# A change to a kernel

A Trainium2 kernel in raw Bass. Each change is traced through the code before it is run; then its result is given, and at the end why.

## The inputs

From the reference program:

~~~python
kernel_name = 'mk_seq_postln_d1_jaxref_r8_22b9d2'
_drawn_inputs = setup_inputs
def setup_inputs(seed: int=0):
    np.random.seed(seed)
    _w = jnp.asarray
    def _L0_attn_setup():
        import jax, jax.numpy as jnp
        import numpy as np
        B, S, E, H = (8, 128, 128, 16)
        EPS = 0.001
        key = jax.random.key(seed)
        ks = jax.random.split(key, 5)
        x = jax.random.normal(ks[0], (B, S, E), dtype=jnp.float32)
        Wq = jax.random.normal(ks[1], (E, E), dtype=jnp.float32) * 0.02
        Wk = jax.random.normal(ks[2], (E, E), dtype=jnp.float32) * 0.02
        Wv = jax.random.normal(ks[3], (E, E), dtype=jnp.float32) * 0.02
        rel_table = jax.random.normal(ks[4], (2 * S - 1, H), dtype=jnp.float32) * 0.02
        gamma = jnp.ones((E,), dtype=jnp.float32)
        beta = jnp.zeros((E,), dtype=jnp.float32)
        return {'x': x, 'Wq': Wq, 'Wk': Wk, 'Wv': Wv, 'rel_table': rel_table, 'gamma': gamma, 'beta': beta}
    _L0_attn_in = _L0_attn_setup()
    def _L0_ffn_setup():
        import jax, jax.numpy as jnp
        import numpy as np
        TOP_K = 4
        key = jax.random.key(seed)
        ks = jax.random.split(key, 5)
        B, T, D = (2, 128, 128)
        P, PD = (32, 32)
        return {'x': jax.random.normal(ks[0], (B, T, D), dtype=jnp.float32), 'hasher_w': jax.random.normal(ks[1], (PD, D), dtype=jnp.float32) * 0.03, 'keys': jax.random.normal(ks[2], (P, PD), dtype=jnp.float32) * 0.1, 'values_down': jax.random.normal(ks[3], (P, D, PD), dtype=jnp.float32) * 0.01, 'values_up': jax.random.normal(ks[4], (P, PD, D), dtype=jnp.float32) * 0.01, 'scale': jnp.full((1,), 0.1, dtype=jnp.float32)}
    _L0_ffn_in = _L0_ffn_setup()
    _d = {'L0_attn_x': _L0_attn_in['x'], 'L0_attn_Wq': _L0_attn_in['Wq'], 'L0_attn_Wk': _L0_attn_in['Wk'], 'L0_attn_Wv': _L0_attn_in['Wv'], 'L0_attn_rel_table': _L0_attn_in['rel_table'], 'L0_attn_gamma': _L0_attn_in['gamma'], 'L0_attn_beta': _L0_attn_in['beta'], 'L0_ffn_hasher_w': _L0_ffn_in['hasher_w'], 'L0_ffn_keys': _L0_ffn_in['keys'], 'L0_ffn_values_down': _L0_ffn_in['values_down'], 'L0_ffn_values_up': _L0_ffn_in['values_up'], 'L0_ffn_scale': _L0_ffn_in['scale']}
    _x0 = _d['L0_attn_x']
    _d['L0_attn_x'] = jax.random.normal(jax.random.fold_in(jax.random.key(seed), 1), (4, 512, 128), dtype=_x0.dtype)
    del _x0
    return _d
def setup_inputs(seed=0):
    import zlib
    import numpy as np
    out = dict(_drawn_inputs(seed))
    spreads = {'L0_attn_gamma': (1.0, 0.2), 'L0_attn_beta': (0.0, 0.1)}
    factors = {'L0_attn_Wq': 8.0,
     'L0_attn_Wk': 8.0,
     'L0_ffn_hasher_w': 42.005,
     'L0_ffn_keys': 41.407,
     'L0_ffn_values_down': 44.173,
     'L0_ffn_values_up': 40.714}
    for name, (base, spread) in spreads.items():
        noise = np.random.default_rng([zlib.crc32(name.encode()), seed]).standard_normal(out[name].shape)
        drawn = base * np.exp(spread * noise) if base else spread * noise
        out[name] = jnp.asarray(drawn.astype(out[name].dtype))
    for name, factor in factors.items():
        out[name] = (out[name] * factor).astype(out[name].dtype)
    return out
~~~

## The kernel

This version passes the check below. Parts that the changes do not touch are left out, as marked.

~~~python
import concourse.bass as bass
from concourse import mybir
from contextlib import ExitStack
def bass_postln_attention_product_key_ffn(nc, x, w_q, w_k, w_v, rel_table, gamma, beta,
                                          hasher_w, keys, values_down, values_up, ffn_scale, out):
    F32, BF16 = mybir.dt.float32, mybir.dt.bfloat16
    ALU, ACT, AX = mybir.AluOpType, mybir.ActivationFunctionType, mybir.AxisListType
    B, S, E = x.shape
    H = rel_table.shape[1]
    D = E // H
    P = 128
    C = S // P
    J = 4
    G = H // J
    U = G * C
    NE, PD = keys.shape
# ... lines 17 to 19 left out
    TOPK = 4
    PARTS = 3
    TERMS = PARTS * PARTS * D
    SHIFT_ROW = 96
# ... lines 24 to 30 left out
    TILE = 32
# ... lines 32 to 35 left out
    CG = sum(constant_from((g + 1) * J - 1) == 0 for g in range(G))
# ... lines 37 to 40 left out
    with ctx:
        def sb(name, shape, dt=F32):
            return ctx.enter_context(nc.sbuf_tensor(name, shape, dt))
        def pb(name, shape, dt=F32):
            return ctx.enter_context(nc.psum_tensor(name, shape, dt))
        def sem(name):
            return ctx.enter_context(nc.semaphore(name))
        ident, ident_bf = sb("ident", [P, P]), sb("ident_bf", [P, P], BF16)
# ... lines 49 to 58 left out
        x_sb = sb("x_sb", [P, B, C, E])
        parts = sb("parts", [P, B, 2, PARTS, S], BF16)
        resid = sb("resid", [P, 2, 2, S])
# ... lines 62 to 67 stand in the diff
        shift_rows = sb("shift_rows", [PARTS * J * C, P], BF16)
        probs = sb("probs", [P, 2, J, S])
        o_sb = sb("o_sb", [P, S])
# ... lines 71 to 73 left out
        bias_v = sb("bias_v", [P, C, H, B, D])
# ... lines 75 to 80 left out
        sim, top, taken = sb("sim", [P, C, NE + 8 - TOPK]), sb("top", [P, C, 8]), sb("taken", [P, C, 8])
# ... lines 82 to 85 left out
        w_parts, w_t = sb("w_parts", [P, C, PARTS, NE], BF16), sb("w_t", [PARTS * NE, S], BF16)
        spread = sb("spread", [PARTS * NE, FJ, NJ, PD], BF16)
# ... lines 88 to 91 left out
        st_ps = pb("st_ps", [P, 3, S])
        sm_ps = pb("sm_ps", [P, 2, S])
        ov_ps = pb("ov_ps", [P, S])
        mi_ps = pb("mi_ps", [P, S])
        si_ps = pb("si_ps", [P, S])
# ... lines 97 to 102 stand in the diff
        proj_loaded = [sem(f"proj_loaded{n}") for n in "qkv"]
        rel_written, rel_loaded = sem("rel_written"), sem("rel_loaded")
        keys_loaded, experts_loaded = sem("keys_loaded"), sem("experts_loaded")
        x_turned, xt_copied, qk_made, v_made = sem("x_turned"), sem("xt_copied"), sem("qk_made"), sem("v_made")
        high_made, resid_made, v_copied = sem("high_made"), sem("resid_made"), sem("v_copied")
        first_mid, first_split, mid_made, low_made = sem("first_mid"), sem("first_split"), sem("mid_made"), sem("low_made")
        last_copied, last_resid = sem("last_copied"), sem("last_resid")
        first_written = [sem(f"first_written_{n}") for n in "qk"]
        parts_written = [sem(f"parts_written{b}") for b in range(B)]
        stack_loaded = [sem(f"stack_loaded{g}") for g in range(G)]
        shift_loaded = [sem(f"shift_loaded{g}") for g in range(G)]
        table_mm, table_copied = sem("table_mm"), sem("table_copied")
        bias_mm, bias_copied, bias_turned, bias_kept = (
            sem("bias_mm"), sem("bias_copied"), sem("bias_turned"), sem("bias_kept"))
        scores_ready, probs_ready, pv_done = sem("scores_ready"), sem("probs_ready"), sem("pv_done")
        sm_ready, max_ready = sem("sm_ready"), sem("max_ready")
        shift_chain, shift_split = sem("shift_chain"), sem("shift_split")
        v_ready, o_copied, rsum_ready = sem("v_ready"), sem("o_copied"), sem("rsum_ready")
        xb_ready = sem("xb_ready")
        misc_ready, misc_done, hidden_made = sem("misc_ready"), sem("misc_done"), sem("hidden_made")
        side_ready, side_done = sem("side_ready"), sem("side_done")
        dve_step, pool_step, act_step = sem("dve_step"), sem("pool_step"), sem("act_step")
        spread_made, w_split, w_chain = sem("spread_made"), sem("w_split"), sem("w_chain")
        tail_spread, tail_copied = sem("tail_spread"), sem("tail_copied")
        tail_made, late_step, late_pool = sem("tail_made"), sem("late_step"), sem("late_pool")
        tail_down, tail_normed = sem("tail_down"), sem("tail_normed")
        tail_up, tail_y, half_made = sem("tail_up"), sem("tail_y"), sem("half_made")
        half_turned = sem("half_turned")
        tail_stats, tail_mv, tail_eps, tail_rstd = (
            sem("tail_stats"), sem("tail_mv"), sem("tail_eps"), sem("tail_rstd"))
        weighed, tail_weighed = sem("weighed"), sem("tail_weighed")
        y_made, y_stored = sem("y_made"), sem("y_stored")
        def maxima_of(t, u, more):
            if t == 0:
                first, last = (EARLY + v * C + sum(x < v for x in FIRST_EXTRA) for v in (u, u + 1))
                return [divmod(k, C) for k in range(first, last) if more or k < U * C]
            return [(u + LEAD, c) for c in range(C) if more or u + LEAD < U]
        JOBS = {0: (["up0"], ["o1"]), 1: ([], ["up1"]), 2: (["shift1", "up2"], []), 3: ([], ["up3"]),
                4: (["up4"], ["up5", "up6"]), 5: ([], ["x1t"]), 6: (["shift2"], ["sim"]), 7: ([], ["down0"]),
# ... lines 142 to 148 stand in the diff
        LAST_JOBS = {0: (["up0"], ["o1"]), 2: (["up1", "shift1"], ["up2"]), 3: (["up3"], []), 4: (["up4"], []),
                     5: (["up5"], ["x1t"]), 6: (["shift2"], ["sim", "up6"]), 7: ([], ["up7", "down0"]),
                     8: ([], ["down1"]), 9: (["shift3", "o0"], ["down2"]), 10: ([], ["down3"]),
                     11: ([], ["wt", "down4"]), 12: (["w0"], ["down5", "w1"]), 13: (["w2"], ["down6", "w3"]),
                     14: (["w4"], ["w5"]), 15: (["shift0", "w6"], ["down7", "w7"])}
        TAIL_JOBS = {0: (["o1"], [f"up{j}" for j in range(FJ)]), 5: ([], ["x1t"]), 6: (["sim"], []), 11: ([], ["wt"])}
        OWN = ("shift0", "shift1", "shift2", "shift3", "o0")
        SPREAD = tuple(f"w{j}" for j in range(FJ))
        SIDE = ("o0", "wt", f"up{FJ - 1}") + SPREAD
        SHIFT_AFTER, NORM_AFTER = 2, 3
# ... lines 159 to 165 stand in the diff
        def after_at(at, n=1):
            k = at[0] * C + at[1] + n
            return k // C, k % C
# ... lines 169 to 230 left out
        def dve_at(f, name):
            names = LATE_STEPS if name in LATE_STEPS else DVE_STEPS
            if f == B - 1:
                return f * len(names) + DVE_STEPS[DVE_STEPS.index("top"):].index(name) + 1
# ... lines 235 to 244 left out
                return (B - 2) * len(LATE_POOL) + (LATE_POOL_TAIL.index(name) + 1)
            return f * len(POOL_STEPS) + ((POOL_TAIL if f == B - 1 else POOL_STEPS).index(name) + 1)
        ACT_TAIL = ["tanh0", "sexp"] + [f"tanh{j}" for j in TAIL_DOWN[1:]]
# ... lines 248 to 258 stand in the diff
            return st_ps[:, g - CG, :], (ov_ps[:, :] if g == CG else st_ps[:, 2, :])
        def split_count(b, a):
            return 2 * (b - 1) + a + 1
        def is0(t):
            return t == 0
# ... lines 264 to 272 left out
        def _(sp):
            def load_queries(t, g):
                src = bass.AP(parts_dram.tensor, t * 2 * PARTS * D * H * S + g * J * S,
                              [[H * S, PARTS * D], [0, PARTS], [1, J * S]])
                sp.dma_start(q_stack[0:TERMS, g * J:(g + 1) * J, :], src).then_inc(stack_loaded[g], 16)
            def load_keys(t, g):
                src = bass.AP(parts_dram.tensor, (t * 2 + 1) * PARTS * D * H * S + g * J * S,
                              [[H * S, PARTS * D], [1, J * S]])
                for i in range(PARTS):
                    sp.dma_start(k_stack[i * PARTS * D:(i + 1) * PARTS * D, g * J:(g + 1) * J, :], src) \
                      .then_inc(stack_loaded[g], 16)
            def load_slice(t, g):
# ... lines 285 to 290 stand in the diff
                sp.wait_ge(misc_done, shift_job(t, g, is_kept))
                sp.dma_start(q_stack[SHIFT_ROW:SHIFT_ROW + PARTS, g * J:(g + 1) * J, :]
                             .rearrange("i h (c q) -> i (h c) q", c=C), shift_rows[:, :]).then_inc(shift_loaded[g], 16)
            sp.sem_inc(y_stored, 1)
            def load_x(b):
                sp.dma_start(x_sb[:, b], x[b].rearrange("(c p) e -> p c e", p=P)).then_inc(x_loaded[b], 16)
            load_x(0)
            load_x(1)
            sp.dma_start(wq_sb[:], w_q).then_inc(proj_loaded[0], 16)
            sp.dma_start(wk_sb[:], w_k).then_inc(proj_loaded[1], 16)
            load_x(2)
            load_x(3)
            sp.dma_start(wv_sb[:], w_v).then_inc(proj_loaded[2], 16)
            sp.dma_start(beta_sb[:], bass.AP(beta.tensor, 0, [[0, P], [1, E]])).then_inc(beta_loaded, 16)
            sp.wait_ge(rel_written, 32)
            sp.dma_start(rel_win[:], bass.AP(rel_dram.tensor, 0, [[H, P], [H * P, NWIN // P], [1, P]])) \
              .then_inc(rel_loaded, 16)
            def write_parts(b, *written):
                for i in range(PARTS):
                    for a in range(2):
                        if b:
                            sp.wait_ge(low_made, split_count(b, a))
                        else:
                            sp.wait_ge(*((high_made, a + 1), (first_mid, a + 1), (first_split, a + 1))[i])
                        rows = parts_dram[b, a].rearrange("(i d) h s -> i h d s" if a == 0 else "(d i) h s -> i h d s",
                                                          i=PARTS)
                        sp.dma_start(rows[i], parts[:, b, a, i]).then_inc(written[a % len(written)], 16)
            write_parts(0, *first_written)
# ... lines 319 to 328 stand in the diff
            sp.dma_start(scale_sb[:], bass.AP(ffn_scale.tensor, 0, [[0, P], [1, 1]])).then_inc(rows_loaded, 16)
            write_parts(1, parts_written[1])
            sp.dma_start(down_sb[:], values_down.rearrange("n d p -> d n p")).then_inc(experts_loaded, 16)
            sp.dma_start(up_sb[:], values_up.rearrange("(j n) p d -> (n p) j d", j=FJ)).then_inc(experts_loaded, 16)
            def round_(t, attention, experts, more, late):
                if attention:
                    if not is0(t):
                        load_slice(t, G - 1)
                    load_shift(t, 1)
                    for b in [1] if t == 0 else range(2, B) if t == 1 else []:
                        sp.wait_ge(parts_written[b], 2 * PARTS * 16)
# ... lines 340 to 342 left out
                    if is0(t):
# ... lines 344 to 356 left out
            def store(f):
                sp.wait_ge(y_made, f + 1)
                apart(sp)
                sp.dma_start(out[f].rearrange("(c p) e -> p c e", p=P), y_out[:]).then_inc(y_stored, 16)
            rounds(sp, round_)
            store(B - 2)
            sp.wait_ge(y_made, B)
            apart(sp)
            sp.dma_start(half_of(out[B - 1], 0), y_out[:, 0:C // 2]).then_inc(y_stored, 16)
            sp.wait_ge(y_stored, 16 * (B + 1) + 1)
        @block.gpsimd
        def _(pool):
            def split_shift(t, g):
                n, m = t * G + g, neg_max[:, g % 2, :]
                pool.wait_ge(max_ready, n * (J * C) + J * C)
                if not (is0(t) and g == 0):
                    pool.wait_ge(misc_ready, shift_job(t, g - 1, is_misc) if g else shift_job(t - 1, G - 1, is_misc))
                    apart(pool)
                nc.gpsimd.tensor_copy(shift_parts[:, 0, :], m).then_inc(shift_chain, 1)
                pool.wait_ge(shift_chain, n * 3 + 1)
                nc.gpsimd.tensor_sub(shift_res[:], m, shift_parts[:, 0, :]).then_inc(shift_chain, 1)
                pool.wait_ge(shift_chain, n * 3 + 2)
                apart(pool)
                nc.gpsimd.tensor_copy(shift_parts[:, 1, :], shift_res[:]).then_inc(shift_chain, 1)
                pool.wait_ge(shift_chain, n * 3 + 3)
                nc.gpsimd.tensor_sub(shift_parts[:, 2, :], shift_res[:], shift_parts[:, 1, :]).then_inc(shift_split, 1)
            def fetch_values(t, g):
                if not is0(t):
                    pool.wait_ge(pv_done, (t - 1) * U + C * (g + 1))
                    apart(pool)
                first = HALF_TILE * (g % 2)
                nc.gpsimd.tensor_copy(v_cur[:, :, g * J:(g + 1) * J, first:first + D],
                                      v_all[:, :, g * J:(g + 1) * J, t, :]).then_inc(v_ready, 1)
# ... lines 390 to 422 left out
            def low_parts(b):
                for a in range(2):
                    pool.wait_ge(mid_made, split_count(b, a))
                    nc.gpsimd.tensor_sub(parts[:, b, a, 2, :], resid[:, b % 2, a], parts[:, b, a, 1, :]) \
                        .then_inc(low_made, 1)
            nc.gpsimd.memset(ident[:], 0.0).then_inc(consts_made, 1)
# ... lines 429 to 433 left out
            nc.gpsimd.memset(k_stack[64:P].bitcast(F32), two_ones).then_inc(stack_set, 1)
            pool.wait_ge(stack_set, 1)
            nc.gpsimd.memset(v_cur[:], 0.0).then_inc(consts_made, 1)
            nc.gpsimd.memset(minus_half[:], -0.5).then_inc(consts_made, 1)
            nc.gpsimd.memset(sim[:, :, NE:], FILLER)
# ... lines 439 to 441 left out
            nc.gpsimd.tensor_copy(ident_bf[:], ident[:]).then_inc(consts_made, 1)
            for half in range(2):
                sums = v_cur[:].rearrange("p c (n k j) w -> p c n k j w", n=PAIRS, k=2)[:, :, :, half]
                last = HALF_TILE * half + D
                for n in range(PAIRS):
                    i = nc.gpsimd.memset(sums[:, :, n, :, last:last + 1], 1.0)
            i.then_inc(consts_made, 1)
            def add_beta(b):
# ... lines 450 to 464 stand in the diff
                if i:
                    pool.wait_ge(spread_made, i)
# ... lines 467 to 474 stand in the diff
            def round_(t, attention, experts, more, late):
                f = t - 1
                if attention and not is0(t):
                    fetch_values(t, G - 1)
                if experts and attention:
                    pool.wait_ge(misc_done, job(t, f"o{PAIRS - 1}", is_kept))
                    nc.gpsimd.tensor_tensor(z[:].rearrange("p c (h d) -> p c h d", d=D),
                                            attn[:].rearrange("p c (h d) -> p c h d", d=D),
                                            bias_v[:, :, :, f, :], ALU.add).then_inc(pool_step, 1)
                if attention:
                    split_shift(t, 1)
                if is0(t):
                    low_parts(B - 1)
                if experts:
                    norm(f, "a", EPS_ATTENTION, z[:], z[:]).then_inc(pool_step, 1)
                    pool.wait_ge(pool_step, pool_at(f, "ascale"))
                    nc.gpsimd.tensor_tensor(z[:], z[:], gamma_sb[:].unsqueeze(1).to_broadcast([P, C, E]),
# ... lines 492 to 500 stand in the diff
                    pool.wait_ge(dve_step, dve_at(f, "top"))
                    nc.gpsimd.tensor_tensor(sdiff[:], sim[:, :, 0:NE], top[:, :, 0:1].to_broadcast([P, C, NE]),
                                            ALU.subtract).then_inc(pool_step, 1)
                if attention:
                    if more:
                        fetch_values(t + 1, 1)
                    split_shift(t, 3)
# ... lines 508 to 512 left out
                if attention:
                    if more:
                        split_shift(t + 1, 0)
                        fetch_values(t + 1, 2)
# ... lines 517 to 540 left out
            pool.wait_ge(dve_step, dve_at(f, "top"))
# ... lines 542 to 556 left out
            half_rstd("c", 0, EPS_LN)
            half_rstd("c", 1, EPS_LN)
        @block.scalar
# ... lines 560 to 569 stand in the diff
            def high_part(b, a):
                act.wait_ge(qk_made, 2 * b + a + 1)
                copy(parts[:, b, a, 0, :], qk_bank(b, a)).then_inc(high_made, 1)
            def high_parts(b):
                for a in range(2):
                    high_part(b, a)
# ... lines 576 to 578 left out
            nc.scalar.dma_start(rel_dram[LAST + 1:, :], bass.AP(rel_table.tensor, LAST * H,
                                                                [[0, NWIN + P // H - LAST - 1], [1, H]])).then_inc(rel_written, 16)
            x_copy(0)
# ... lines 582 to 590 stand in the diff
            copy(rel_t[:], mi_ps[:, :]).then_inc(table_copied, 1)
            act.wait_ge(table_mm, 2)
            copy(keys_t[:], si_ps[0:PD, 0:NE]).then_inc(table_copied, 1)
            middle_parts(2)
            act.wait_ge(table_mm, 3)
            copy(sim_w[:], si_ps[:, 0:NE]).then_inc(table_copied, 1)
            def bias_copy(g):
                act.wait_ge(bias_mm, g - CG + 2)
                if g >= CG + 2:
                    act.wait_ge(bias_turned, g - CG - 1)
# ... lines 601 to 603 left out
                copy(turned[:, 0:n, :], made)
                copy(turned[:, n:, :], made[:, n - 1:n, :].to_broadcast([P, H - n, HPB])).then_inc(bias_copied, 1)
            def bias_keep(g):
                act.wait_ge(bias_turned, g - CG + 1)
                copy(bias_v[:, :, g * J:(g + 1) * J].rearrange("p c j b d -> p c (j b d)"),
                     bias_banks(g)[1].rearrange("p (c n) -> p c n", c=C)).then_inc(bias_kept, 1)
            def bias_spread():
                act.wait_ge(bias_mm, 1)
                n = CG * J * B * D
                copy(bias_v[:, :, 0:CG * J].rearrange("p c h b d -> p c (h b d)"),
                     st_ps[:, 2, 0:n].unsqueeze(1).to_broadcast([P, C, n])).then_inc(bias_kept, 1)
            def shift_copy(t, g):
                act.wait_ge(misc_ready, shift_job(t, g, is_misc))
                if not (is0(t) and g == 0):
                    act.wait_ge(shift_loaded[(g - 1) % G], 16 * (t if g == 0 else t + 1))
                copy(shift_rows[:, :], mi_bf[0:PARTS * J * C, 0:P]).then_inc(misc_done, 1)
# ... lines 620 to 624 left out
            def last_parts(a):
                act.wait_ge(qk_made, 2 * B - a)
                copy(parts[:, B - 1, a, 0, :], qk_bank(B - 1, a)).then_inc(high_made, 1)
                act.wait_ge(low_made, split_count(1, a))
                copy(resid[:, 1, a], qk_bank(B - 1, a)).then_inc(last_copied, 1)
# ... lines 630 to 639 left out
            def o_copy(t, n, in_round):
                act.wait_ge(pv_done, t * U + 2 * C * (n + 1))
# ... lines 642 to 645 left out
                copy(o_sb[:], ov_ps[:]).then_inc(o_copied, 1)
            def expert_copy(t, name):
                f = t - 1
                if name == "x1t":
                    act.wait_ge(misc_ready, job(t, name, is_misc))
                    copy(x1_t[:], mi_ps[:]).then_inc(misc_done, 1)
                    return
                if name == "sim":
                    act.wait_ge(misc_ready, job(t, name, is_misc))
                    copy(sim[:, :, 0:NE], mi_ps[:, 0:C * NE].rearrange("p (c n) -> p c n", c=C)).then_inc(misc_done, 1)
                    return
                if name == "wt":
                    act.wait_ge(side_ready, job(t, name, is_side))
                    copy(w_t[:], si_bf[0:PARTS * NE, 0:S]).then_inc(side_done, 1)
                elif name in SPREAD:
# ... lines 661 to 664 left out
                    copy(w_rows[:, j], si_ps[:]).then_inc(side_done, 1)
                else:
                    act.wait_ge(misc_ready, job(t, name, is_misc))
                    j = int(name[4:])
                    nc.scalar.activation(tanh_sb[:, j % 3, :], mi_ps[:], ACT.Tanh, scale=0.5).then_inc(act_step, 1)
            def round_(t, attention, experts, more, late):
# ... lines 671 to 679 left out
                for u in range(U):
# ... lines 681 to 686 left out
                    if u == 3 and is0(t):
                        middle_parts(B - 1)
                        act.wait_ge(rows_loaded, 32)
                        copy(half_scale[:], scale_sb[:], 0.5).then_inc(table_copied, 1)
# ... lines 691 to 705 left out
            act.wait_ge(pv_done, B * U)
            act.wait_ge(side_ready, job(B - 1, "o0", is_side))
            copy(o_sb[:], ov_ps[:]).then_inc(o_copied, 1)
            act.wait_ge(half_turned, 1)
            copy(x1_t[:, 0:S // 2], mi_ps[:, 0:S // 2])
            act.wait_ge(misc_ready, job(B, "x1t", is_misc))
            copy(x1_t[:, S // 2:], ov_ps[:, S // 2:]).then_inc(misc_done, 1)
# ... lines 713 to 723 left out
            def tail_rows(j):
                act.wait_ge(tail_spread, TAIL_SPREAD.index(j) + 1)
                copy(w_rows[:, j], tail_bank(j)).then_inc(tail_copied, 1)
# ... lines 727 to 734 left out
        def _(dve):
            nc.vector.memset(q_stack[64:P].bitcast(F32), 0.0).then_inc(rows_cleared, 1)
            def resid_part(b, a):
                dve.wait_ge(high_made, 2 * b + a + 1)
                nc.vector.tensor_sub(resid[:, b % 2, a], qk_bank(b, a), parts[:, b, a, 0, :]).then_inc(resid_made, 1)
            def resids(b):
                for a in range(2):
                    resid_part(b, a)
            def v_copy(b):
                dve.wait_ge(v_made, b + 1)
                nc.vector.tensor_copy(v_all[:, :, :, b, :].rearrange("p c h d -> p (c h) d"),
                                      v_bank(b).rearrange("p (n d) -> p n d", d=D)).then_inc(v_copied, 1)
            resids(0)
            for a in range(2):
# ... lines 749 to 759 stand in the diff
                if pos % J == 0 and c == 0 and not (is0(t) and pos // J < 2):
                    dve.wait_ge(shift_split, t * G + pos // J - 1)
                col = (pos % J) * C + c
                nc.vector.tensor_reduce(neg_max[:, g % 2, col:col + 1], sm_ps[:, c % 2, :], AX.X, ALU.max,
# ... lines 764 to 769 stand in the diff
                    dve.wait_ge(side_ready, job(in_round, name, is_side))
                else:
                    dve.wait_ge(misc_ready, job(in_round, name, is_misc))
                bank, done = (si_ps, side_done) if is_side(name) else (mi_ps, misc_done)
                o = bank[:].rearrange("p (c j k w) -> p c j k w", c=C, j=J, k=2)
                nc.vector.reciprocal(rsum[:], o[:, :, :, :, D]).then_inc(rsum_ready, 1)
                dve.wait_ge(rsum_ready, t * PAIRS + n + 1)
                for k in range(2):
                    g = 2 * n + k
                    i = nc.vector.tensor_tensor(attn[:, :, g * J * D:(g + 1) * J * D].rearrange("p c (j d) -> p c j d", d=D),
                                                o[:, :, :, k, 0:D], rsum[:, :, :, k].unsqueeze(3).to_broadcast([P, C, J, D]),
                                                ALU.mult)
                i.then_inc(done, 1)
            def add_bias(f, part):
                heads = slice(part.start // D, part.stop // D)
# ... lines 785 to 791 left out
            def stats_of(f, k, src, chunks=range(C)):
                into, _, done = norm_buffers(k)
# ... lines 794 to 797 left out
            def mv_of(f, k):
                of, into, done = norm_buffers(k)
# ... lines 800 to 814 left out
            def weigh_spread(t, j):
                dve.wait_ge(hidden_made, hidden_count(t - 1, j))
                dve.wait_ge(side_ready, job(t, f"w{j}", is_side))
                nc.vector.tensor_tensor(hid[:, j], hid[:, j], si_ps[:], ALU.mult).then_inc(weighed, 1)
# ... lines 819 to 846 left out
            def expert_steps(t, u, s, place):
# ... lines 848 to 858 left out
                elif at == place["stats_b"]:
                    dve.wait_ge(pool_step, pool_at(f, "resid"))
# ... lines 861 to 865 left out
                elif at == place["top"]:
                    dve.wait_ge(misc_done, job(t, "sim", is_kept))
# ... lines 868 to 881 left out
            def late_y(f, in_round):
# ... lines 883 to 920 left out
            def half_stats(k, half, src):
                into, of = (late_stats, late_mv) if k == "c" else (stats, mv)
# ... lines 923 to 964 left out
            dve.wait_ge(misc_done, job(B, "sim", is_kept))
# ... lines 966 to 999 left out
        def _(pe):
            mi_bf, si_bf = mi_ps[:, :].bitcast(BF16), si_ps[:, :].bitcast(BF16)
            pitch = rel_t[:, :].ap[0][0]
            def turn_x(b):
                pe.wait_ge(x_loaded[b], 16)
                for c in range(C):
                    i = nc.tensor.transpose(turned_bank(b)[:, c * P:(c + 1) * P], x_sb[:, b, c, :], ident[:])
# ... lines 1007 to 1020 stand in the diff
                i.then_inc(v_made, 1)
            def tiled(dst, weights, moving, **flags):
                for n in range(weights.shape[-1] // TILE):
                    i = nc.tensor.matmul(dst[n * TILE:(n + 1) * TILE], weights[:, n * TILE:(n + 1) * TILE], moving,
                                         **flags)
                return i
            def tiled_turn(dst, src, idn):
                for n in range(src.shape[-1] // TILE):
                    i = nc.tensor.transpose(dst[n * TILE:(n + 1) * TILE], src[:, n * TILE:(n + 1) * TILE], idn)
                return i
            def whole(dst, weights, moving, **flags):
                return nc.tensor.matmul(dst, weights, moving, **flags)
# ... lines 1033 to 1040 stand in the diff
                        start=True, stop=True).then_inc(sm_ready, 1)
            def scores(t, u, j):
                n, g, kc, k = t * U + u, u // C, u % C, u * J + j
                if j == 0 and kc == 0:
                    pe.wait_ge(shift_loaded[g], 16 * t + 16)
                if is0(t) and k == 2:
                    pe.wait_ge(bias_kept, G - CG + 1)
                if not (is0(t) and k < 3):
                    pe.wait_ge(probs_ready, J * n + j + 1 - scores_since(k))
                tiled(st_ps[:, score_bank(k), :], k_stack[:, g * J + j, kc * P:(kc + 1) * P],
                      q_stack[:, g * J + j, :], start=True, stop=True).then_inc(scores_ready, 1)
            def values(t, u):
                n, g, kc = t * U + u, u // C, u % C
                if kc == 0:
                    if is0(t) and g == 0:
                        pe.wait_ge(bias_kept, 2)
                    pe.wait_ge(v_ready, t * G + g + 1)
# ... lines 1058 to 1095 left out
            def misc(t, name, kind):
# ... lines 1097 to 1119 left out
                elif name.startswith("shift"):
                    g = int(name[5:])
                    pe.wait_ge(shift_split, (t + 1 if g == 0 else t) * G + g + 1)
# ... lines 1123 to 1133 left out
                elif name == "sim":
                    pe.wait_ge(misc_done, job(t, "x1t", is_kept))
# ... lines 1136 to 1138 left out
                elif name == "wt":
                    pe.wait_ge(w_split, f + 1)
                    pe.wait_ge(spread_made, PARTS)
# ... lines 1142 to 1144 left out
                elif name in SPREAD:
                    pe.wait_ge(side_done, job(t, "wt", is_side))
                    i = spread_weights(bank[:, :], int(name[1:]))
                else:
# ... lines 1149 to 1151 left out
                    i = tiled(mi_ps[:], down_sb[:, j * NJ:(j + 1) * NJ, :].rearrange("k n d -> k (n d)"), x1_t[:],
                              start=True, stop=True)
                i.then_inc(ready, 1)
            def spread_weights(bank, j, product=tiled):
                return product(bank, spread[:, j].rearrange("r n p -> r (n p)"), w_t[:], start=True, stop=True)
            early = [divmod(k, C) for k in range(EARLY)]
            def early_maxima(n, most=J * C + 2, product=whole):
                for _ in range(n):
                    if early and EARLY - len(early) < most:
# ... lines 1161 to 1167 stand in the diff
            def bias_product(g, kc, piece=0, pieces=1):
                n = constant_from((g + 1) * J - 1) + 1
                first, last = piece * n // pieces, (piece + 1) * n // pieces
                for j in range(J):
# ... lines 1172 to 1174 left out
                    i = nc.tensor.matmul(bias_banks(g)[0][j * TILE:(j + 1) * TILE, first * HPB:last * HPB],
# ... lines 1176 to 1180 left out
            turn_x(0)
            turn_x(1)
            pe.wait_ge(proj_loaded[0], 16)
            make_qk(0, 0)
# ... lines 1185 to 1221 stand in the diff
            for kc in range(C):
                for piece in range(2):
                    bias_product(G - 1, kc, piece, 2)
                    early_maxima(1, product=tiled)
            early_maxima(EARLY, J * C + 2, tiled)
            pe.wait_ge(table_copied, 3)
            make_qk(B - 1, 1)
            early_maxima(1, EARLY)
# ... lines 1230 to 1232 left out
            early_maxima(1, EARLY)
            bias_turn(CG)
            early_maxima(1, EARLY)
            bias_turn(G - 1)
            early_maxima(1, EARLY)
# ... lines 1238 to 1240 left out
            def round_(t, attention, experts, more, late):
# ... lines 1242 to 1246 left out
                for u in range(U):
# ... lines 1248 to 1260 left out
                    if is0(t) and u == 0:
                        pe.wait_ge(bias_copied, G - CG)
# ... lines 1263 to 1283 left out
            def tail_spreading(j):
                spread_weights(tail_bank(j), j, product=whole).then_inc(tail_spread, 1)
# ... lines 1286 to 1309 left out
            pe.wait_ge(misc_done, job(B, "sim", is_kept))
# ... lines 1311 to 1358 left out
~~~

## The check

Each version is built for the chip and then run in the instruction-level simulator with its race detector on. The run must end, and the outputs must be finite and agree with the reference within bounds. A version can fail by a data race, a semaphore race, a deadlock, NaN or inf, wrong values, a read of memory that it has not written, or a refusal by the build. The simulator fills memory that was never written with NaN and refuses most reads of bytes that still belong to an earlier tile.

## Change 1, to the kernel above

~~~diff
--- before.py
+++ after.py
@@ -62,6 +62,8 @@
         v_all = sb("v_all", [P, C, H, B, D])
         v_cur = sb("v_cur", [P, C, H, TILE])
         q_stack, k_stack = sb("q_stack", [P, H, S], BF16), sb("k_stack", [P, H, S], BF16)
+        pick_q = sb("pick_q", [P, J, TILE], BF16)
+        pick_k = sb("pick_k", [P, PARTS, J, TILE], BF16)
         neg_max = sb("neg_max", [P, 2, J * C])
         shift_parts = sb("shift_parts", [P, P // (J * C), J * C], BF16)
         shift_res = sb("shift_res", [P, J * C])
@@ -97,6 +99,7 @@
         parts_dram = nc.dram_tensor("parts_dram", [B, 2, PARTS * D, H, S], BF16, kind="Internal").ap()
         rel_dram = nc.dram_tensor("rel_dram", [NWIN + P // H, H], F32, kind="Internal").ap()
         waits_met = sem("waits_met")
+        picks_made, stack_made, stack_copied = sem("picks_made"), sem("stack_made"), sem("stack_copied")
         consts_made, stack_set, rows_cleared = sem("consts_made"), sem("stack_set"), sem("rows_cleared")
         x_loaded = [sem(f"x_loaded{b}") for b in range(B)]
         rows_loaded, beta_loaded = sem("rows_loaded"), sem("beta_loaded")
@@ -142,7 +145,7 @@
                 8: (["up7"], ["down1"]), 9: (["shift3", "o0"], ["down2"]), 10: ([], ["down3"]),
                 11: (["wt", "down4"], ["w1"]), 12: (["w0"], ["down5"]), 13: (["w2"], ["down6", "w3"]),
                 14: (["shift0", "w4"], ["down7", "w5"]), 15: (["w6"], ["w7"])}
-        SECOND_JOBS = {0: ([], ["o1"]), 2: (["shift1"], []), 6: (["x1t"], ["sim", "shift2"]), 7: ([], ["down0"]),
+        SECOND_JOBS = {0: ([], ["o1"]), 2: (["shift1"], []), 5: ([], ["shift2"]), 6: ([], ["x1t"]), 7: (["sim"], ["down0"]),
                        8: ([], ["down1"]), 9: (["shift3"], ["down2"]), 10: (["o0"], ["down3"]),
                        11: (["wt"], ["down4"]), 12: (["w0"], ["down5", "w1"]), 13: (["w2"], ["down6", "w3"]),
                        14: (["shift0", "w4"], ["down7", "w5"]), 15: (["w6"], ["w7"])}
@@ -159,7 +162,7 @@
         LAST_WEIGHED = {(12, 1): 0, (12, 3): 1, (13, 1): 2, (13, 3): 3, (14, 1): 4, (14, 3): 5, (15, 0): 6, (15, 1): 7}
         PLACES = dict(attend=(0, 3), stats_a=(1, 3), stats_b=(4, 0), top=(7, 3), late_y=(8, 3), weights=(9, 1),
                       share=(9, 2), half=(10, 3), stats_c=(11, 1))
-        SECOND_PLACES = dict(attend=(0, 3), stats_a=(1, 3), stats_b=(4, 2), top=(6, 3), late_y=(8, 1),
+        SECOND_PLACES = dict(attend=(0, 3), stats_a=(1, 3), stats_b=(4, 2), top=(7, 2), late_y=(8, 1),
                              weights=(9, 1), share=(9, 3), half=(10, 1), stats_c=(11, 1))
         LAST_PLACES = dict(attend=(1, 0), stats_a=(1, 3), stats_b=(4, 0), top=(7, 1), late_y=(7, 3), weights=(8, 3),
                            share=(9, 3), half=(10, 1), stats_c=(11, 0))
@@ -248,11 +251,16 @@
         def act_at(f, name):
             return f * len(ACT_STEPS) + ((ACT_TAIL if f == B - 1 else ACT_STEPS).index(name) + 1)
         def turned_bank(b):
-            return [st_ps[:, 0, :], ov_ps[:, :], sm_ps[:, 0, :], sm_ps[:, 1, :]][b]
+            return [st_ps[:, 0, :], ov_ps[:, :], mi_ps[:, :], si_ps[:, :]][b]
         def qk_bank(b, a):
-            return [(st_ps[:, 1, :], st_ps[:, 2, :]), (mi_ps[:, :], si_ps[:, :])][b % 2][a]
+            return [(st_ps[:, 1, :], st_ps[:, 2, :]), (mi_ps[:, :], st_ps[:, 1, :]), (ov_ps[:, :], st_ps[:, 0, :]),
+                    (mi_ps[:, :], si_ps[:, :])][b][a]
         def v_bank(b):
-            return [st_ps[:, 0, :], ov_ps[:, :]][b % 2]
+            return [st_ps[:, 0, :], si_ps[:, :], st_ps[:, 2, :], si_ps[:, :]][b]
+        def stack_bank(j, a):
+            return [(st_ps[:, 1, :], st_ps[:, 2, :]), (ov_ps[:, :], st_ps[:, 0, :])][j % 2][a]
+        def loads_of(t, g):
+            return (PARTS + 1) * t + 1 if g == 0 else (PARTS + 1) * (t + 1)
         def x_t(b):
             return hid[:, b, :]
         def bias_banks(g):
@@ -285,6 +293,9 @@
                 if not is0(t):
                     sp.wait_ge(scores_ready, (t - 1) * (J * U) + J * C * (g + 1))
                     apart(sp)
+                if t == 1 and g == 0:
+                    sp.dma_start(q_stack[TERMS:SHIFT_ROW, 0:J, :], q_stack[TERMS:SHIFT_ROW, J:2 * J, :]) \
+                      .then_inc(stack_loaded[g], 16)
                 load_queries(t, g)
                 load_keys(t, g)
             def load_shift(t, g):
@@ -319,10 +330,10 @@
             sp.wait_ge(stack_set, 1)
             sp.wait_ge(rows_cleared, 1)
             sp.wait_ge(first_written[0], PARTS * 16)
-            load_queries(0, 0)
+            load_queries(0, 1)
             sp.wait_ge(first_written[1], PARTS * 16)
-            load_keys(0, 0)
-            for g in range(1, G):
+            load_keys(0, 1)
+            for g in range(2, G):
                 load_slice(0, g)
             load_shift(0, 0)
             sp.dma_start(gamma_sb[:], bass.AP(gamma.tensor, 0, [[0, P], [1, E]])).then_inc(rows_loaded, 16)
@@ -450,15 +461,20 @@
                 pool.wait_ge(x_turned, b + 1)
                 nc.gpsimd.tensor_tensor(x_sb[:, b], x_sb[:, b], beta_sb[:].unsqueeze(1).to_broadcast([P, C, E]),
                                         ALU.add).then_inc(xb_ready, 1)
+            nc.gpsimd.memset(pick_q[:], 0.0)
+            nc.gpsimd.memset(pick_k[:], 0.0).then_inc(picks_made, 1)
+            pool.wait_ge(picks_made, 1)
+            chosen = ident[:, 0:J * D].rearrange("p (j d) -> p j d", j=J)
+            nc.gpsimd.tensor_copy(pick_q[:, :, 0:D * PARTS].rearrange("p j (d r) -> p j d r", r=PARTS),
+                                  chosen.unsqueeze(3).to_broadcast([P, J, D, PARTS]))
+            for i in range(PARTS):
+                into = pick_k[:, i, :, 0:D * PARTS].rearrange("p j (d r) -> p j d r", r=PARTS)
+                n = nc.gpsimd.tensor_copy(into[:, :, :, i], chosen)
+            n.then_inc(picks_made, 1)
             pool.wait_ge(beta_loaded, 16)
+            pool.wait_ge(first_split, 2)
             add_beta(0)
             add_beta(1)
-            low_parts(1)
-            low_parts(2)
-            pool.wait_ge(v_copied, B)
-            for g in range(G):
-                fetch_values(0, g)
-            add_beta(2)
             for i in range(PARTS):
                 rows = slice(i * NE, (i + 1) * NE)
                 pool.wait_ge(consts_made, 8)
@@ -467,8 +483,14 @@
                 nc.gpsimd.tensor_copy(spread[rows], ident[rows, rows].rearrange("r (j n) -> r j n", j=FJ).unsqueeze(3)
                                       .to_broadcast([NE, FJ, NJ, PD])).then_inc(spread_made, 1)
             pool.wait_ge(spread_made, PARTS)
+            low_parts(1)
+            pool.wait_ge(v_copied, B)
+            for g in range(G):
+                fetch_values(0, g)
+            add_beta(2)
             add_beta(3)
             split_shift(0, 0)
+            low_parts(2)
             for n, a in enumerate((1, 0)):
                 pool.wait_ge(last_copied, n + 1)
                 nc.gpsimd.tensor_sub(resid[:, 1, a], resid[:, 1, a], parts[:, B - 1, a, 0, :]).then_inc(last_resid, 1)
@@ -492,9 +514,12 @@
                                             ALU.mult).then_inc(pool_step, 1)
                     pool.wait_ge(pool_step, pool_at(f, "gamma"))
                     nc.gpsimd.tensor_tensor(z[:], z[:], x_sb[:, f], ALU.add).then_inc(pool_step, 1)
+                    if t == 1:
+                        split_shift(t, 2)
                     norm(f, "b", EPS_LN, x1[:, f % 2], z[:]).then_inc(pool_step, 1)
                 if attention:
-                    split_shift(t, 2)
+                    if t != 1:
+                        split_shift(t, 2)
                     if more:
                         fetch_values(t + 1, 0)
                 if experts:
@@ -560,10 +585,15 @@
         def _(act):
             def copy(dst, src, scale=1.0):
                 return nc.scalar.activation(dst, src, ACT.Copy, scale=scale)
+            def middle_part(b, a):
+                act.wait_ge(*((last_resid, 2 - a) if b == B - 1 else (resid_made, 2 * b + a + 1)))
+                copy(parts[:, b, a, 1, :], resid[:, b % 2, a]).then_inc(mid_made if b else first_mid, 1)
             def middle_parts(b):
                 for a in range(2):
-                    act.wait_ge(*((last_resid, 2 - a) if b == B - 1 else (resid_made, 2 * b + a + 1)))
-                    copy(parts[:, b, a, 1, :], resid[:, b % 2, a]).then_inc(mid_made if b else first_mid, 1)
+                    middle_part(b, a)
+            def stack_copy(j, a):
+                act.wait_ge(stack_made, 2 * j + a + 1)
+                copy((q_stack, k_stack)[a][0:SHIFT_ROW, j, :], stack_bank(j, a)[0:SHIFT_ROW]).then_inc(stack_copied, 1)
             def x_copy(b):
                 act.wait_ge(x_turned, b + 1)
                 copy(x_t(b), turned_bank(b)).then_inc(xt_copied, 1)
@@ -582,9 +612,20 @@
             x_copy(1)
             high_parts(0)
             middle_parts(0)
+            act.wait_ge(stack_set, 1)
+            act.wait_ge(rows_cleared, 1)
+            stack_copy(0, 0)
+            stack_copy(0, 1)
             x_copy(2)
+            stack_copy(1, 0)
+            stack_copy(1, 1)
+            stack_copy(2, 0)
+            stack_copy(2, 1)
             x_copy(3)
-            high_parts(1)
+            high_part(1, 0)
+            stack_copy(3, 0)
+            stack_copy(3, 1)
+            high_part(1, 1)
             middle_parts(1)
             high_parts(2)
             act.wait_ge(table_mm, 1)
@@ -749,11 +790,7 @@
                 dve.wait_ge(first_mid, a + 1)
                 nc.vector.tensor_sub(parts[:, 0, a, 2, :], resid[:, 0, a], parts[:, 0, a, 1, :]).then_inc(first_split, 1)
             v_copy(0)
-            resids(1)
             v_copy(1)
-            resids(2)
-            v_copy(2)
-            v_copy(3)
             def maximum(t, pos, c):
                 n, g = t * U + pos, (pos // J) % G
                 dve.wait_ge(sm_ready, C * n + c + 1)
@@ -764,6 +801,12 @@
                                         negate=True).then_inc(max_ready, 1)
             for k in range(EARLY):
                 maximum(0, *divmod(k, C))
+                if k in (5, 7):
+                    resid_part(1, (k - 5) // 2)
+                if k in (7, 8):
+                    v_copy(k - 5)
+                if k in (10, 12):
+                    resid_part(2, (k - 10) // 2)
             def attend(t, n, in_round):
                 name = f"o{n}"
                 if is_side(name):
@@ -1007,14 +1050,9 @@
                 i.then_inc(x_turned, 1)
             def make_qk(b, a):
                 pe.wait_ge(xt_copied, b + 1)
-                if b >= 2:
-                    pe.wait_ge(high_made, 2 * (b - 2) + a + 1)
-                    pe.wait_ge(resid_made, 2 * (b - 2) + a + 1)
                 nc.tensor.matmul(qk_bank(b, a), (wq_sb, wk_sb)[a][:], x_t(b), start=True, stop=True).then_inc(qk_made, 1)
             def make_v(b):
                 pe.wait_ge(xt_copied, b + 1)
-                if b >= 2:
-                    pe.wait_ge(v_copied, b - 1)
                 for c in range(C):
                     i = nc.tensor.matmul(v_bank(b)[:, c * P:(c + 1) * P], x_t(b)[:, c * P:(c + 1) * P], wv_sb[:],
                                          start=True, stop=True)
@@ -1033,8 +1071,11 @@
             def maximum_scores(t, pos, c, product=tiled):
                 n, h = t * U + pos, pos % U
                 k = C * n + c
-                if pos % J == 0 and c == 0:
-                    pe.wait_ge(stack_loaded[pos // J % G], 16 * (PARTS + 1) * (t + pos // U + 1))
+                if is0(t) and pos < J:
+                    if c == 0:
+                        pe.wait_ge(stack_copied, 2 * pos + 2)
+                elif pos % J == 0 and c == 0:
+                    pe.wait_ge(stack_loaded[pos // J % G], 16 * loads_of(t + pos // U, pos // J % G))
                 if not (is0(t) and pos == 0 and c < 2):
                     pe.wait_ge(max_ready, k - 1)
                 product(sm_ps[:, c % 2, :], q_stack[0:SHIFT_ROW, h, c * P:(c + 1) * P], k_stack[0:SHIFT_ROW, h, :],
@@ -1161,7 +1202,8 @@
                         maximum_scores(0, *early.pop(0), product=product)
             def bias_turn(g):
                 pe.wait_ge(bias_copied, g - CG + 1)
-                pe.wait_ge(v_copied, B) if g == CG else pe.wait_ge(bias_kept, 1)
+                if g > CG:
+                    pe.wait_ge(bias_kept, 1)
                 for c in range(C):
                     i = turn(bias_banks(g)[1][:, c * P:(c + 1) * P], bias_t[:, g % 2, c * P:(c + 1) * P], ident[:])
                 i.then_inc(bias_turned, 1)
@@ -1185,37 +1227,79 @@
             pe.wait_ge(proj_loaded[1], 16)
             make_qk(0, 1)
             turn_x(2)
-            turn_x(3)
             pe.wait_ge(proj_loaded[2], 16)
             make_v(0)
+            make_v(1)
+            def queries_stack(j):
+                for i in range(PARTS):
+                    n = nc.tensor.matmul(stack_bank(j, 0)[i * TILE:(i + 1) * TILE], pick_q[:, j, :], parts[:, 0, 0, i, :],
+                                         start=True, stop=True)
+                n.then_inc(stack_made, 1)
+            def keys_stack(j, terms=range(PARTS)):
+                for k in terms:
+                    for i in range(PARTS):
+                        n = nc.tensor.matmul(stack_bank(j, 1)[i * TILE:(i + 1) * TILE], pick_k[:, k, j, :],
+                                             parts[:, 0, 1, k, :], start=(k == 0), stop=(k == PARTS - 1))
+                    if k == PARTS - 1:
+                        n.then_inc(stack_made, 1)
+            pe.wait_ge(picks_made, 2)
+            pe.wait_ge(first_split, 1)
+            queries_stack(0)
+            pe.wait_ge(resid_made, 2)
+            pe.wait_ge(first_mid, 2)
+            keys_stack(0, range(PARTS - 1))
+            pe.wait_ge(first_split, 2)
+            keys_stack(0, range(PARTS - 1, PARTS))
+            queries_stack(1)
+            early_maxima(2, product=tiled)
+            pe.wait_ge(v_copied, 1)
+            keys_stack(1)
+            pe.wait_ge(v_copied, 2)
+            turn_x(3)
+            early_maxima(1)
+            pe.wait_ge(stack_copied, 2)
+            queries_stack(2)
+            keys_stack(2)
+            early_maxima(1)
             make_qk(1, 0)
+            early_maxima(1)
+            pe.wait_ge(stack_copied, 4)
+            queries_stack(3)
+            keys_stack(3)
+            early_maxima(1)
+            pe.wait_ge(stack_copied, 5)
             make_qk(1, 1)
-            make_v(1)
+            early_maxima(1)
+            pe.wait_ge(stack_copied, 6)
+            make_v(2)
+            early_maxima(1)
+            make_v(3)
+            early_maxima(1)
+            pe.wait_ge(stack_copied, 8)
             make_qk(2, 0)
+            early_maxima(1)
             make_qk(2, 1)
-            pe.wait_ge(high_made, 4)
-            pe.wait_ge(resid_made, 4)
+            early_maxima(1)
+            pe.wait_ge(high_made, 3)
+            pe.wait_ge(resid_made, 3)
             pe.wait_ge(rel_loaded, 16)
             for n in range(NWIN // P):
                 i = turn(mi_ps[:, n * P:(n + 1) * P], rel_win[:, n, :], ident[:])
             i.then_inc(table_mm, 1)
-            make_v(2)
-            make_v(3)
             pe.wait_ge(keys_loaded, 32)
+            pe.wait_ge(v_copied, B)
             turn(si_ps[0:PD, 0:NE], keys_sb[:], ident[0:NE, 0:NE]).then_inc(table_mm, 1)
-            pe.wait_ge(xt_copied, B)
-            early_maxima(2)
+            early_maxima(1)
             pe.wait_ge(table_copied, 2)
             nc.tensor.matmul(si_ps[:, 0:NE], hasher_sb[:], keys_t[:], start=True, stop=True).then_inc(table_mm, 1)
-            pe.wait_ge(v_copied, B)
-            pe.wait_ge(high_made, 6)
-            pe.wait_ge(resid_made, 6)
             for kc in range(C):
                 i = nc.tensor.matmul(st_ps[:, 2, 0:CG * J * B * D], rel_t[:, LAST:LAST + P],
                                      v_all[:, kc, 0:CG * J].rearrange("p h b d -> p (h b d)"),
                                      start=(kc == 0), stop=(kc == C - 1))
                 early_maxima(1)
             i.then_inc(bias_mm, 1)
+            pe.wait_ge(high_made, 6)
+            pe.wait_ge(resid_made, 6)
             for kc in range(C):
                 bias_product(CG, kc)
                 early_maxima(1, product=tiled)
~~~

### Trace

1. The diff, hunk by hunk.
- Lines 62, 97: new SBUF `pick_q` [128,4,32] and `pick_k` [128,3,4,32], bf16; semaphores `picks_made`, `stack_made`, `stack_copied`.
- 142, 159: `SECOND_JOBS` moves shift2, x1t, sim; `SECOND_PLACES` top to (7,2).
- 248: new bank maps for `turned_bank`, `qk_bank`, `v_bank`; new `stack_bank`, `loads_of`.
- 285, 319: SP copies `q_stack[72:96]` from heads 4:8 to heads 0:4 at t=1; group 0 is no longer loaded at t=0.
- 450 to 492: GpSimd builds the picks, moves `low_parts(1)`, `low_parts(2)`, and `split_shift(1, 2)`.
- 560, 582: ScalarE gets `stack_copy` into `q_stack`/`k_stack[0:96]`.
- 749, 764: VectorE moves `resids(1)`, `resids(2)`, `v_copy(2)`, `v_copy(3)` among the early maxima.
- 1007 to 1185: TensorE loses the waits in `make_qk`, `make_v`, `bias_turn(CG)` and gains the stack matmuls.

2. Numbers: B=4, S=512, H=16, D=8, C=4, J=4, G=4, U=16, TERMS=72, SHIFT_ROW=96. Each [128,512] fp32 slice is one bank; the total stays 3+2+1+1+1=8. Turned banks: st0, ov, mi, si. QK banks: (st1,st2), (mi,st1), (ov,st0), (mi,si). V banks: st0, si, st2, si. Stack banks: even j (st1,st2), odd j (ov,st0).

3. Picks. Both memsets come before `wait_ge(picks_made, 1)`; the four copies write the partitions they read, and the last raises the count to 2, which TensorE awaits. `chosen` is `ident[:, 0:32]`, finished earlier: the `ident_bf` copy already reads it. Query row 32i+3d+r holds part i of dimension d; key row 32i+3d+k holds part k. All nine products appear, and columns 24:32 of the picks are zero, so the gap rows are zero. Outputs start at partitions 0, 32, 64, legal column tiles. In `keys_stack` three groups are open in one bank, one per quadrant; the Trainium skill, "PSUM — Partial Sum Buffer", says groups in different quadrants are independent.

4. Rows 72:96 at t=1. The DRAM layout uses rows 0:72. For heads 0:4 `stack_copy` overwrites rows 64:96 of both stacks, so rows 72:88 hold data. The added DMA refills `q_stack[72:96, 0:4]` with the cleared rows of heads 4:8, so leftover finite key rows meet zeros. Count for g=0: none at t=0, 1+1+3=5 at t=1, `loads_of(1,0)`=5, `loads_of(2,0)`=9. For g=1 at t=0: 4. The counts agree, and the wait on `scores_ready` ≥ 16 precedes the overwrite.

5. First bank reuses. `make_v(0)` into st0 follows `xt_copied` ≥ 2. `make_v(1)` into si is its first use. `queries_stack(0)` into st1: `first_split` ≥ 1 follows `resid_part(0,0)` on VectorE, and `first_mid` follows `high_part(0,0)`. `keys_stack(0)` into st2 has `resid_made` ≥ 2. `queries_stack(1)` into ov follows `x_copy(1)`. `keys_stack(1)` into st0 has `v_copied` ≥ 1; `turn_x(3)` into si has `v_copied` ≥ 2.

6. Middle reuses, with ScalarE's order: s(0,0), s(0,1), x2, s(1,0), s(1,1), s(2,0), s(2,1), x3, h(1,0), s(3,0), s(3,1), h(1,1).
- stack 2 into st1, st2: `stack_copied` ≥ 2.
- `make_qk(1,0)` into mi, last read by `x_copy(2)`: does anything order it? Maxima k=0,1,2,3 are issued, then k=4 after `make_qk(1,0)`. Counting: two, one after `turn_x(3)` (k=2), one after `keys_stack(2)` (k=3). So k=4 with `stack_copied` ≥ 4 comes after `make_qk(1,0)`. Before it, TensorE has waited on `stack_copied` ≥ 2 and, in `turn_x(3)`, only on `x_loaded[3]`. `make_qk(1,0)` itself waits `xt_copied` ≥ 2.

7. Following that gap. `x_copy(2)` raises `xt_copied` to 3 and stands after s(0,1) on ScalarE, so `stack_copied` ≥ 2 says nothing about it. All TensorE waits between `turn_x(2)` and `make_qk(1,0)`: `proj_loaded[2]`, `xt_copied` 1 and 2, `picks_made` 2, `first_split` 1 and 2, `resid_made` 2, `first_mid` 2, `stack_copied` 2, `v_copied` 1 and 2, `x_loaded[3]`, and `max_ready` ≥ k−1 for k=2,3. The VectorE chain behind `max_ready` ≥ 2 holds `v_copy(0)`, `v_copy(1)` and two maxima, which wait on `v_made` and `sm_ready`, both from TensorE. None passes through `x_copy(2)`. Is the count of early maxima right? `early_maxima(2, product=tiled)` pops (0,0), (0,1); the next two pop (0,2), (0,3); (1,0), the first to wait `stack_copied` ≥ 4, is popped after `make_qk(1, 0)`. Does `turn_x(3)` hide a wait? Its printed body has only `x_loaded[b]` and the increment of `x_turned`, and `x_copy(2)` waits on `x_turned` ≥ 3, the opposite direction. `make_qk` has lost its `b >= 2` waits, which would not apply to b=1 in any case. So the matmul `nc.tensor.matmul(qk_bank(1, 0), ...)` writes mi while `copy(x_t(2), turned_bank(2))` may still read mi. The Trainium skill, "PSUM — Partial Sum Buffer", says a TensorE write and a ScalarE read of one bank and quadrant collide without arbitration. The call order in the diff is `keys_stack(2)`, `early_maxima(1)`, `make_qk(1, 0)`, `early_maxima(1)`, `pe.wait_ge(stack_copied, 4)`, with no wait on `xt_copied` ≥ 3 until `make_v(2)`. The two accesses are unordered; timing puts the copy well ahead, but no semaphore does.

8. Later reuses. Stack 3 into ov, st0: `stack_copied` ≥ 4. `make_qk(1,1)` into st1: ≥ 5. `make_v(2)` into st2: ≥ 6. `make_v(3)` into si: `xt_copied` ≥ 4 covers `x_copy(3)`. `make_qk(2,·)` into ov, st0: ≥ 8. The table turn into mi has `high_made` and `resid_made` ≥ 3; the keys turn into si has `v_copied` ≥ 4, which also covers `v_copy(2)` for the st2 bias product. `bias_product(CG)` has both counts at 6. The product for G−1 writes `st_ps[:, g-CG]`, after the same waits, which cover `resid_part(1,1)` on st1.

9. Cycles in the prologue. `resid_part(1,0)` after k=5 needs h(1,0), which needs `make_qk(1,0)` (before k=4) and x3, s(2,1), all issued earlier. `resid_part(1,1)` after k=7 needs `make_qk(1,1)` (before k=6). `v_copy(3)` after k=8 needs `make_v(3)`, issued before k=8. `resid_part(2,0)` after k=10 needs `make_qk(2,0)` (before k=9) and `middle_parts(1)`, fed after k=7. `resid_part(2,1)` after k=12 needs k=12, issued in the bias loop behind `table_copied` ≥ 2, which needs `high_parts(2)` only. No cycle shows.

10. `resid` reuse. `resid_part(2,a)` writes `resid[:, 0, a]`, last read by `middle_parts(0)` and VectorE's own subtraction; `high_made` ≥ 5 lies after `middle_parts(0)` on ScalarE. Moving `low_parts(2)` behind `split_shift(0, 0)` keeps the `low_made` order 1, 2, 3; it needs `middle_parts(2)`, fed after k=12.

11. `SECOND_JOBS` and the earlier `split_shift(1, 2)`: the `job` and `shift_job` counters are left out. As printed, sim comes before top at (7,2), and x1t before sim.

12. Weighing. The operands are legal, so the build should accept the kernel. The write of mi by `make_qk(1, 0)` against the read by `x_copy(2)` lacks any ordering on every schedule and falls in the prologue, before the reordered jobs of round 1. The race detector should report it first, as a data race on a PSUM bank.

Verdict before the run: it fails with a data race (chance of passing: 22 in 100).

### Result

The version failed with a data race.

~~~text
PsumBankConflict: PSUM bank conflict (core 0): PE WRITE(mi_ps) and the earlier Activation READ(mi_ps) both use PSUM bank 6, partitions 0-31, and nothing orders them: the earlier instruction is Activation instruction #13 and engine PE is only synchronized with Activation instructions through #12.
Prior Instruction I-783 : ACT Activation wait:S[x_turned]>=3 out=[dt.float32@hid_set+1024:[[4096, 128], [1, 512]]] in=[dt.float32@mi_ps_set:[[512, 128], [1, 512]], 0, 1, 0] func=ActivationFunctionType.Copy  update:S[xt_copied]++1
Current Instruction I-2715 :  PE Matmult wait:S[xt_copied]>=2 out=[dt.float32@mi_ps_set:[[512, 128], [1, 512]]] in=[dt.float32@hid_set+512:[[4096, 128], [1, 512]], dt.float32@wq_sb_set:[[128, 128], [1, 128]]] start_tensor_calc=True stop_tensor_calc=True tile_size=(128, 128) tile_position=(0, 0)  update:S[qk_made]++1
~~~

## Trying a fix

Step 7 found this fault. Bank 6 is `mi_ps`; Activation #13 is `x_copy(2)`, whose increment makes `xt_copied` 3. `make_qk(1, 0)` asks for only 2, so PE stands at #12. The repair can supply the third count before that matmul.

~~~diff
--- before.py
+++ after.py
@@ -1262,4 +1262,5 @@
             keys_stack(2)
             early_maxima(1)
+            pe.wait_ge(xt_copied, 3)
             make_qk(1, 0)
             early_maxima(1)
~~~

The third `xt_copied` increment comes with the end of `x_copy(2)`, so the write of `mi_ps` follows its read. No cycle arises: `x_copy(2)` needs `x_turned` ≥ 3 and the first two stack copies, all fed by matmuls issued earlier. The other printed bank reuses in the prologue have their waits. The remaining risk is a hidden fault in round 1, where the moved jobs and `split_shift(1, 2)` rest partly on lines left out. Chance of passing: 77 in 100.

The patched version passed the check.

The run bears out the cause: with the wait the race report is gone, and no second fault shows. The patch cures it, as the count awaited is the one that `x_copy(2)` itself raises. The try gave a wrong reason for #12: `xt_copied` ≥ 2 reaches only `x_copy(1)`, and #12 comes from the wait on `stack_copied` ≥ 2, whose second count `stack_copy(0, 1)` raises just before `x_copy(2)`. It gives up only the unordered overlap of that copy with the matmul. The forecast's doubt about round 1 rested on left-out lines; the pass settles it for the simulator, and the patched version was not run on a chip.

## Why change 1 failed

Two engines on one bank and quadrant need a semaphore between them; the rule comes from the Trainium skill, "PSUM — Partial Sum Buffer". Before the change `turned_bank(2)` was `sm_ps[:, 0, :]`, so the two calls shared no bank, and `pe.wait_ge(xt_copied, B)` guarded that one. By that page, a chip can raise a collision error and copy wrong data when the two overlap.

The trace in hindsight. Step 7 decided it. Two steps hold false words, neither affecting the forecast.
- Step 5: "`make_v(0)` into st0 follows `xt_copied` ≥ 2". The printed wait is ≥ 1, enough for `x_copy(0)`.
- Step 9: "needs `high_parts(2)` only". The two copies also wait for `table_mm` ≥ 1 and ≥ 2, behind `rel_loaded`, `keys_loaded`, `v_copied` ≥ 4 and `resid_made` ≥ 3.

Step 7's "timing puts the copy well ahead" was a guess, not run. Steps 3 (`ident` finished), 8 (`CG`), 9 (`EARLY`) and 11 rested on left-out lines. The patched version differs by one wait, and its pass settles those doubts for the simulator. The trace named no second fault.

To carry over. When a change remaps PSUM banks or reorders the matmuls that fill them, list each bank's users in order. For each access to a bank and quadrant that another engine used earlier, check that the waits before it reach, directly or through a further engine, the end of that earlier use or of a later compute instruction or drain on the same engine. The count of the instruction just before that use is not enough.
